# A change to a kernel

A Trainium2 kernel in Tile for eight cores. Each change is traced through the code before it is run; then its result is given, and at the end why.

## The inputs

From the reference program:

~~~python
kernel_name = 'mk_macaron_d1_jaxref_r8_d07b52'
~~~

The reference program's inputs, by name, type and shape, before any split over the cores:

~~~text
L0_attn_x: bfloat16 [4, 1024, 128]
L0_attn_w_qkv: bfloat16 [128, 384]
L0_attn_w_proj: bfloat16 [128, 128]
L0_ffn_router_w: bfloat16 [128, 14]
L0_ffn_rms_w: bfloat16 [14, 128]
L0_ffn_w1: bfloat16 [14, 128, 256]
L0_ffn_w2: bfloat16 [14, 256, 128]
L0_ffn_rms_w_s: bfloat16 [2, 128]
L0_ffn_w1_s: bfloat16 [2, 128, 256]
L0_ffn_w2_s: bfloat16 [2, 256, 128]
~~~

## The kernel

This version passes the check below. Lines that stand in the diff are not repeated here, as marked.

~~~python
import math
import ml_dtypes
import numpy as np
import concourse.bass as bass
from concourse import mybir
from concourse.libnrt import PhysicalAddress, get_dma_mask_from_physical, logical_to_physical_core_id
F32 = mybir.dt.float32
BF16 = mybir.dt.bfloat16
U32 = mybir.dt.uint32
ACT = mybir.ActivationFunctionType
ALU = mybir.AluOpType
AX = mybir.AxisListType
EPS = 1e-5
RMS_EPS = 1.1920929e-07
GATE_EPS = 1e-9
NODE = 128
CHIP = 8
H, DH = 16, 8
SCALE = DH ** -0.5
def input_shard_spec():
    return {"L0_attn_x": (("core_a", "core_b"), None, None)}
def _bf(a):
    return np.asarray(a, np.float32).astype(ml_dtypes.bfloat16)
def _split3(v):
    v = np.asarray(v, np.float64)
    hi = _bf(v).astype(np.float64)
    mid = _bf(v - hi).astype(np.float64)
    lo = _bf(v - hi - mid).astype(np.float64)
    return hi, mid, lo
def _tables():
    slopes = np.array([2.0 ** (-0.5 * (i + 1)) for i in range(H)]) / SCALE
    hi, mid, lo = _split3(slopes)
    kc = np.zeros((2, 128, 8, 2, 64), np.float32)
    qc = np.zeros((2, 128, 512), np.float32)
    mk = np.zeros((2, 128, 64), np.float32)
    sc = np.zeros((128, 8), np.float32)
    u = np.arange(512)
    for par in range(2):
        tok_own = 2 * u + par
        tok_peer = 2 * u + 1 - par
        for r in range(4):
            for s, tok in enumerate((tok_own, tok_peer)):
                t2 = tok.reshape(8, 64)
                for j in range(3):
                    kc[par, 32 * r + 8 + j, :, s, :] = 8 * (t2 // 8)
                    kc[par, 32 * r + 11 + j, :, s, :] = t2 % 8
            for j in range(2):
                qc[par, 32 * r + 14 + j] = 128 * (u // 64) + 64
        w = np.arange(64)
        ktok = np.concatenate([2 * w + par, 2 * w + 1 - par])
        qtok = 2 * w + par
        mk[par] = (ktok[:, None] <= qtok[None, :])
    for g in range(4):
        for r in range(4):
            h = 4 * g + r
            for j in range(2):
                sc[32 * r + 8 + 3 * j, g] = hi[h]
                sc[32 * r + 9 + 3 * j, g] = mid[h]
                sc[32 * r + 10 + 3 * j, g] = lo[h]
                sc[32 * r + 14 + j, 4 + g] = -(hi, mid)[j][h]
    return kc.reshape(2, 128, 1024), qc, mk, sc
def kernel(tc, ins, outs):
    nc = tc.nc
    x_in = ins["L0_attn_x"]
    out = outs[0]
    kc_np, qc_np, mk_np, sc_np = _tables()
    kc_d = nc.inline_tensor(_bf(kc_np), name="kc_tab")
    qc_d = nc.inline_tensor(_bf(qc_np), name="qc_tab")
    mk_d = nc.inline_tensor(_bf(mk_np), name="mk_tab")
    sc_d = nc.inline_tensor(sc_np, name="sc_tab")
    idf_d = nc.inline_tensor(np.eye(128, dtype=np.float32), name="idf_tab")
    idb_d = nc.inline_tensor(_bf(np.eye(128)), name="idb_tab")
    misc_np = np.zeros((128, 24), np.float32)
# ... lines 74 to 80 stand in the diff
        tc.sbuf_pool(name="big", bufs=1) as bp,
        tc.sbuf_pool(name="work", bufs=2) as wp,
# ... lines 83 to 91 stand in the diff
        nc.sync.dma_start(xt[:], xv[bass.ds(par, 1)].squeeze(0))
        rms_b = cp.tile([16, 128], BF16, name="rms_b")
        nc.scalar.dma_start(rms_b[0:2, :], ins["L0_ffn_rms_w_s"][:])
        nc.scalar.dma_start(rms_b[2:16, :], ins["L0_ffn_rms_w"][:])
        idb = cp.tile([128, 128], BF16, name="idb")
        nc.scalar.dma_start(idb[:], idb_d[:])
        w1 = bp.tile([128, 16, 256], BF16, name="w1")
        w2 = bp.tile([128, 16, 2, 128], BF16, name="w2")
        nc.scalar.dma_start(w1[:, 0:2], ins["L0_ffn_w1_s"][:].rearrange("e d f -> d e f"))
        misc = cp.tile([128, 24], F32, name="misc")
        nc.scalar.dma_start(misc[:], misc_d[:])
        idf = cp.tile([128, 128], F32, name="idf")
        nc.scalar.dma_start(idf[:], idf_d[:])
        nc.sync.dma_start(w1[:, 2:6], ins["L0_ffn_w1"][0:4].rearrange("e d f -> d e f"))
        rw_b = cp.tile([128, 14], BF16, name="rw_b")
        nc.scalar.dma_start(rw_b[:], ins["L0_ffn_router_w"][:])
        nc.scalar.dma_start(w2[:, 0:2], ins["L0_ffn_w2_s"][:].rearrange("e (p c) d -> p e c d", c=2))
        for a, b in ((4, 10), (10, 14)):
            nc.sync.dma_start(w1[:, 2 + a:2 + b], ins["L0_ffn_w1"][a:b].rearrange("e d f -> d e f"))
        for a, b in ((0, 4), (4, 10), (10, 14)):
            nc.sync.dma_start(w2[:, 2 + a:2 + b], ins["L0_ffn_w2"][a:b].rearrange("e (p c) d -> p e c d", c=2))
        wqkv = bp.tile([128, 3, 4, 4, 8], BF16, name="wqkv")
        nc.sync.dma_start(wqkv[:], ins["L0_attn_w_qkv"][:].rearrange("d (t g r k) -> d t g r k", t=3, g=4, r=4))
        wpj = bp.tile([128, 128], BF16, name="wpj")
        nc.sync.dma_start(wpj[:], ins["L0_attn_w_proj"][:])
        kc = bp.tile([128, 2, 512], BF16, name="kc")
        nc.sync.dma_start(kc[:], kc_d[:].rearrange("two p (s n) -> two p s n", s=2)[bass.ds(par, 1)].squeeze(0))
        qc = bp.tile([128, 512], BF16, name="qc")
        nc.sync.dma_start(qc[:], qc_d[:][bass.ds(par, 1)].squeeze(0))
        mk = cp.tile([128, 64], BF16, name="mk")
        nc.sync.dma_start(mk[:], mk_d[:][bass.ds(par, 1)].squeeze(0))
        sc = cp.tile([128, 8], F32, name="sc")
        nc.sync.dma_start(sc[:], sc_d[:])
        warm = cp.tile([128, 512], BF16, name="warm")
        nc.vector.memset(warm[:], 0.0)
# ... lines 127 to 135 stand in the diff
        wqa = bp.tile([128, 2, 4, 4, 32], BF16, name="wqa")
        vaug = bp.tile([128, 8, 16, 32], BF16, name="vaug")
        hown = bp.tile([128, 2, 256], BF16, name="hown")
        hpeer = bp.tile([128, 2, 256], BF16, name="hpeer")
        kaug = [bp.tile([128, 2, 512], BF16, name="kaug%d" % g) for g in range(4)]
        qaug = [bp.tile([128, 512], BF16, name="qaug%d" % g) for g in range(4)]
# ... lines 142 to 294 stand in the diff
        def engines(src, dst, n, skip=0):
            free = get_dma_mask_from_physical(src, dst)
            got = [e for e in range(16) if free >> e & 1][skip:skip + n]
            assert len(got) == n, (src, dst, free)
            return sum(1 << e for e in got)
        def send_peer(cc, s):
            for arm in tc.SwitchCoreId([mybir.EngineType.Pool], n=NODE):
                me = arm.pa.phys
                base = arm.logical - arm.logical % CHIP
                peer = phys(base + ((arm.logical % CHIP) ^ 1))
                pa = PhysicalAddress.from_phys(peer)
                cc.remote_dma(
                    hpeer[:, s], hown[:, s], remote_sem=cc.sems[s], pid=pa.pnc, routing_id=pa.rid,
                    dma_engine_mask=engines(me, peer, 8),
                )
            cc.wait_inc(cc.sems[s], 8, acquire=[hpeer[:, s]])
        def send_root(cc, s, fin):
            for arm in tc.SwitchCoreId([mybir.EngineType.Pool], n=NODE):
                me = arm.pa.phys
                rank = arm.logical % CHIP
                root = phys(arm.logical - rank)
                pa = PhysicalAddress.from_phys(root)
                for t in range(2):
                    cc.remote_dma(
                        obuf[:, 2 * s + t, rank // 2, rank % 2], fin[:, t], remote_sem=cc.sems[2 + s], pid=pa.pnc, routing_id=pa.rid,
                        dma_engine_mask=engines(me, root, 4, 4 * t),
                    )
                if rank == 0:
                    cc.wait_inc(cc.sems[2 + s], 64, acquire=[obuf[:, 2 * s:2 * s + 2]])
        def ho(s):
            return hown[:, s].rearrange("p (a n) -> p a n", a=4)
        def hp(s):
            return hpeer[:, s].rearrange("p (a n) -> p a n", a=4)
        def do_q(s, g):
            qp = pm.tile([128, 256], F32, name="qp", tag="m")
            nc.tensor.matmul(qp[:], wqa[:, 0, g].rearrange("d r k -> d (r k)"), hown[:, s], start=True, stop=True)
            nc.vector.scalar_tensor_tensor(qaug[g][:, 256 * s:256 * s + 256], qp[:], sc[:, g:g + 1], qc[:, 256 * s:256 * s + 256], ALU.add, ALU.add)
        def do_k(s, g):
            kp = pm.tile([128, 4, 2, 64], F32, name="kp", tag="m")
            wk = wqa[:, 1, g].rearrange("d r k -> d (r k)")
            nc.tensor.matmul(kp[:, :, 0], wk, ho(s), start=True, stop=True)
            nc.tensor.matmul(kp[:, :, 1], wk, hp(s), start=True, stop=True)
            nc.vector.scalar_tensor_tensor(kaug[g][:, s], kp[:].rearrange("p a b n -> p (a b n)"), sc[:, 4 + g:5 + g], kc[:, s], ALU.add, ALU.add)
        def do_v(s):
            wv = wqkv[:, 2].rearrange("d g r k -> d (g r k)")
            vp = pm.tile([128, 4, 16, 8], F32, name="vp", tag="m")
            for i, hx in enumerate((ho(s), hp(s))):
                for b in range(4):
                    nc.tensor.matmul(vp[64 * i:64 * i + 64, b].rearrange("p h k -> p (h k)"), hx[:, b], wv, start=True, stop=True, tile_position=(0, 64 * i))
            nc.vector.tensor_copy(vaug[:, 4 * s:4 * s + 4, :, 0:8].rearrange("p b h k -> p (b h) k"), vp[:].rearrange("p b h k -> p (b h) k"))
        def g_qk(s, gs, first_v=False):
            for n, g in enumerate(gs):
                if not (s and g < 0):
                    do_k(s, g)
                yield
                if first_v and n == 0:
                    do_v(s)
                    yield
        def g_q(s, gs):
            for g in gs:
                do_q(s, g)
                yield
        def s_units(s, gs):
            b = 4 * s
            units = []
            for g in gs:
                for rp in range(2):
                    if s:
                        units.append((rp, 512, [(g, 0, 0, 256, 0), (g, 1, 0, 256, 256)], False))
                        units.append((rp, 512, [(g, 2, 0, 256, 0), (g, 3, 0, 256, 256)], False))
                    units.append((rp, 512, [
                        (g, b, 0, 256, 192), (g, b + 3, 192, 64, 0), (g, b + 2, 128, 64, 64), (g, b + 1, 64, 64, 128),
                        (g, b + 2, 192, 64, 448)], True))
            for rp in range(2):
                units.append((rp, 256, [(gs[0], b + 1, 128, 128, 0), (gs[1], b + 1, 128, 128, 128)], False))
            return units
        def attention(hooks):
            units = []
            for s in range(2):
                for gs in ((0, 1), (2, 3)):
                    us = s_units(s, gs)
                    for n, u in enumerate(us):
                        units.append((s, gs, n, len(us), u))
            accs = {}
            done = {}
            seen = set()
# ... lines 381 to 405 stand in the diff
                    for j in range(2):
                        r = 2 * rp + j
                        ks = kaug[g][32 * r:32 * r + 16, kb // 4, 128 * (kb % 4):128 * (kb % 4) + 128]
                        nc.tensor.matmul(
                            S[:, j, o:o + w], ks, qaug[g][32 * r:32 * r + 16, 256 * s + q0:256 * s + q0 + w],
                            start=True, stop=True, tile_position=(32 * r, 0),
# ... lines 412 to 444 stand in the diff
            pp = pm.tile([128, 2, 128], F32, name="pp", tag="m")
            for t in range(2):
                nc.tensor.matmul(pp[:, t], oT[:, t], wpj[:], start=True, stop=True)
            nc.vector.tensor_tensor(x2[:, 2 * s:2 * s + 2], pp[:], x1[:, 2 * s:2 * s + 2], ALU.add)
            yield
        def chain(*gens):
            for g in gens:
                yield from g
        nc.gpsimd.memset(obuf[:], 0.0)
        ov = out[:].rearrange("b (t p q) d -> p t b (q d)", t=4, q=2)
        ENG = {mybir.EngineType.Activation, mybir.EngineType.PE, mybir.EngineType.DVE}
# ... lines 456 to 586 stand in the diff
                    else:
                        lag = min(n - 6, 5)
                    while len(held) > lag:
                        flush(held.pop(0))
                    if n < 8:
                        next(f, None)
                while held:
                    flush(held.pop(0))
            for s in range(2):
                send_root(cc, s, fin[s])
                for t in range(2 * s, 2 * s + 2):
                    nc.sync.dma_start(ov[:, t], obuf[:, t].rearrange("p b q d -> p b (q d)"))
~~~

## The check

Each version is built for the chip and then run in the instruction-level simulator with its race detector on. The run must end, and the outputs must be finite and agree with the reference within bounds. A version can fail by a data race, a semaphore race, a deadlock, NaN or inf, wrong values, a read of memory that it has not written, or a refusal by the build. The simulator fills memory that was never written with NaN and refuses most reads of bytes that still belong to an earlier tile. Tile gives a tile its slot at its first write; tiles of one tag take their slots in the order in which the code first writes them, while other ready work may be reordered; a deadlock over slots is found when the kernel is built.

## Change 1, to the kernel above

~~~diff
--- before.py
+++ after.py
@@ -74,7 +74,7 @@
     misc_np[:, 0:14] = np.arange(14)[None, :]
     misc_np[:, 16:20] = -0.5
     misc_d = nc.inline_tensor(misc_np, name="misc_tab")
-    gd = [nc.dram_tensor("gates_dram%d" % s, [14, 256], BF16) for s in range(4)]
+    gd = [nc.dram_tensor("gates_dram%d" % s, [14, n], BF16) for s, n in enumerate((512, 256, 256))]
     par = nc.sync.partition_id() % 2
     with (
         tc.sbuf_pool(name="const", bufs=1) as cp,
@@ -83,9 +83,9 @@
         tc.sbuf_pool(name="abuf", bufs=14) as ap_,
         tc.sbuf_pool(name="gbuf", bufs=4) as gp_,
         tc.sbuf_pool(name="pbuf", bufs=6) as pp_,
-        tc.psum_pool(name="pz", bufs=2) as pz,
-        tc.psum_pool(name="pacc", bufs=2) as pacc,
-        tc.psum_pool(name="pm", bufs=2) as pm,
+        tc.psum_pool(name="pz", bufs=3) as pz,
+        tc.psum_pool(name="pacc", bufs=1) as pacc,
+        tc.psum_pool(name="pm", bufs=1) as pm,
     ):
         xt = bp.tile([128, 4, 128], BF16, name="xt")
         xv = x_in[0].rearrange("(t p two) d -> two p t d", two=2, p=128)
@@ -127,9 +127,10 @@
         tl = cp.tile([128, 8], F32, name="tl")
         nc.vector.memset(tl[:], 0.0)
         nc.scalar.activation(tl[:], tl[:], ACT.Silu)
-        for _ in range(14):
-            wz = pz.tile([128, 512], F32, name="wz", tag="z")
-            nc.tensor.matmul(wz[:], warm[:, 0:128], warm[:], start=True, stop=True)
+        def warmup(n):
+            for _ in range(n):
+                wz = pz.tile([128, 512], F32, name="wz", tag="z")
+                nc.tensor.matmul(wz[:], warm[:, 0:128], warm[:], start=True, stop=True)
         rw32 = cp.tile([128, 14], F32, name="rw32")
         rmsT = cp.tile([128, 16], F32, name="rmsT")
         w1s = bp.tile([128, 16, 256], BF16, name="w1s")
@@ -142,153 +143,144 @@
         x1 = bp.tile([128, 4, 128], F32, name="x1")
         x2 = bp.tile([128, 4, 128], F32, name="x2")
         obuf = bp.tile([128, 4, 4, 2, 128], BF16, name="obuf")
-        neg = misc[:, 16:18]
         def prep_w1(e, eng):
             eng.tensor_scalar(w1s[:, e], w1[:, e], rmsT[:, e:e + 1], None, ALU.mult)
-        def ln_stats(src, s):
-            mv = wp.tile([128, 2, 2], F32, name="mv")
-            st = wp.tile([128, 2, 6], F32, name="st")
-            for t in range(2):
-                nc.vector.bn_stats(st[:, t], src[:, 2 * s + t])
-            for t in range(2):
+        def ln_stats(src, n):
+            mv = wp.tile([128, n, 2], F32, name="mv%d" % n)
+            st = wp.tile([128, n, 6], F32, name="st%d" % n)
+            for t in range(n):
+                nc.vector.bn_stats(st[:, t], src[:, t])
+            for t in range(n):
                 nc.vector.bn_aggr(mv[:, t], st[:, t])
             return mv
         class Pre:
             pass
-        def g_norm(p, src, s):
-            mv = ln_stats(src, s)
-            ab = wp.tile([128, 2, 2], F32, name="ab")
+        def g_norm(p, src, n, h32_eng):
+            mv = ln_stats(src, n)
+            ab = wp.tile([128, 2, n], F32, name="ab%d" % n)
             nc.vector.tensor_scalar(ab[:, 1], mv[:, :, 1], 1.0 + RMS_EPS, RMS_EPS * EPS, ALU.mult, ALU.add)
-            pw = wp.tile([128, 2, 2], F32, name="pw")
-            nc.gpsimd.tensor_tensor(pw[:, 1], ab[:, 1], neg, ALU.pow)
+            pw = wp.tile([128, 2, n], F32, name="pw%d" % n)
+            nc.gpsimd.tensor_tensor(pw[:, 1], ab[:, 1], misc[:, 16:16 + n], ALU.pow)
             nc.vector.tensor_scalar(ab[:, 0], mv[:, :, 1], EPS, None, ALU.add)
-            nc.gpsimd.tensor_tensor(pw[:, 0], ab[:, 0], neg, ALU.pow)
-            yield
-            xs = wp.tile([128, 2, 128], F32, name="xs")
-            tp = pm.tile([128, 2, 128], F32, name="tp", tag="m")
-            for t in range(2):
-                nc.vector.tensor_scalar(xs[:, t], src[:, 2 * s + t], mv[:, t, 0:1], pw[:, 1, t:t + 1], ALU.subtract, ALU.mult)
+            nc.gpsimd.tensor_tensor(pw[:, 0], ab[:, 0], misc[:, 16:16 + n], ALU.pow)
+            yield
+            xs = wp.tile([128, n, 128], F32, name="xs%d" % n)
+            for t in range(n):
+                nc.vector.tensor_scalar(xs[:, t], src[:, t], mv[:, t, 0:1], pw[:, 1, t:t + 1], ALU.subtract, ALU.mult)
+            yield
+            tp = pm.tile([128, n, 128], F32, name="tp%d" % n, tag="m")
+            for t in range(n):
                 nc.tensor.transpose(tp[:, t], xs[:, t], idf[:])
-            yield
-            p.h16 = wp.tile([128, 256], BF16, name="h16")
-            nc.vector.tensor_copy(p.h16[:], tp[:])
-            yield
-            p.h32 = wp.tile([128, 256], F32, name="h32")
-            nc.vector.tensor_copy(p.h32[:], tp[:])
-            p.ir = wp.tile([128, 2], F32, name="ir")
+            h16 = wp.tile([128, 128 * n], BF16, name="h16_%d" % n)
+            p.h16 = [h16[:, 256 * i:256 * i + 256] for i in range(n // 2)]
+            tpf = tp[:].rearrange("p t n -> p (t n)")
+            for i in range(n // 2):
+                nc.vector.tensor_copy(p.h16[i], tpf[:, 256 * i:256 * i + 256])
+            p.h32 = wp.tile([128, 128 * n], F32, name="h32_%d" % n)
+            if h32_eng is nc.scalar:
+                nc.scalar.activation(p.h32[:], tpf, ACT.Copy)
+            else:
+                nc.vector.tensor_copy(p.h32[:], tpf)
+            p.ir = wp.tile([128, n], F32, name="ir%d" % n)
             nc.vector.tensor_tensor(p.ir[:], pw[:, 0], ab[:, 1], ALU.mult)
             nc.vector.tensor_tensor(p.ir[:], p.ir[:], pw[:, 1], ALU.mult)
-        def g_gates(p, dram):
-            lp = pm.tile([128, 2, 14], F32, name="lp", tag="m")
-            for t in range(2):
+        def g_gates(p, n, dram):
+            W = lambda shape, dt, name: wp.tile(shape, dt, name="%s_%d" % (name, n))
+            lp = pm.tile([128, n, 14], F32, name="lp%d" % n, tag="m")
+            for t in range(n):
                 nc.tensor.matmul(lp[:, t], p.h32[:, 128 * t:128 * t + 128], rw32[:], start=True, stop=True)
-            lg = wp.tile([128, 2, 14], F32, name="lg")
-            nc.vector.tensor_tensor(lg[:], lp[:], p.ir[:].unsqueeze(2).to_broadcast([128, 2, 14]), ALU.mult)
-            m8 = wp.tile([128, 2, 8], F32, name="m8")
-            i8 = wp.tile([128, 2, 8], U32, name="i8")
-            for t in range(2):
+            lg = W([128, n, 14], F32, "lg")
+            nc.vector.tensor_tensor(lg[:], lp[:], p.ir[:].unsqueeze(2).to_broadcast([128, n, 14]), ALU.mult)
+            m8 = W([128, n, 8], F32, "m8")
+            i8 = W([128, n, 8], U32, "i8")
+            for t in range(n):
                 nc.vector.max(m8[:, t], lg[:, t])
-            ee = wp.tile([128, 2, 2, 14], F32, name="ee")
-            d = wp.tile([128, 2, 14], F32, name="d")
-            nc.vector.tensor_tensor(d[:], lg[:], m8[:, :, 0:1].to_broadcast([128, 2, 14]), ALU.subtract)
-            for t in range(2):
+            ee = W([128, n, 2, 14], F32, "ee")
+            d = W([128, n, 14], F32, "d")
+            nc.vector.tensor_tensor(d[:], lg[:], m8[:, :, 0:1].to_broadcast([128, n, 14]), ALU.subtract)
+            for t in range(n):
                 nc.vector.max_index(i8[:, t], m8[:, t], lg[:, t])
-            idx = wp.tile([128, 2, 2], F32, name="idx")
+            yield
+            th = W([128, n, 14], F32, "th")
+            nc.scalar.activation(th[:], d[:], ACT.Tanh, scale=0.5)
+            idx = W([128, n, 2], F32, "idx")
             nc.vector.tensor_copy(idx[:], i8[:, :, 0:2])
-            io = misc[:, 0:14].unsqueeze(1).to_broadcast([128, 2, 14])
-            o1 = wp.tile([128, 2, 14], F32, name="o1")
-            o2 = wp.tile([128, 2, 14], F32, name="o2")
-            nc.vector.tensor_tensor(o1[:], io, idx[:, :, 0:1].to_broadcast([128, 2, 14]), ALU.is_equal)
-            nc.vector.tensor_tensor(o2[:], io, idx[:, :, 1:2].to_broadcast([128, 2, 14]), ALU.is_equal)
+            io = misc[:, 0:14].unsqueeze(1).to_broadcast([128, n, 14])
+            o1 = W([128, n, 14], F32, "o1")
+            o2 = W([128, n, 14], F32, "o2")
+            nc.vector.tensor_tensor(o1[:], io, idx[:, :, 0:1].to_broadcast([128, n, 14]), ALU.is_equal)
+            nc.vector.tensor_tensor(o2[:], io, idx[:, :, 1:2].to_broadcast([128, n, 14]), ALU.is_equal)
+            yield
+            nc.vector.tensor_scalar(th[:], th[:], -1.0, 1.0, ALU.mult, ALU.add)
             nc.vector.tensor_tensor(o1[:], o1[:], o2[:], ALU.add)
-            yield
-            th = wp.tile([128, 2, 14], F32, name="th")
-            nc.scalar.activation(th[:], d[:], ACT.Tanh, scale=0.5)
-            yield
-            nc.vector.tensor_scalar(th[:], th[:], -1.0, 1.0, ALU.mult, ALU.add)
-            rc = wp.tile([128, 2, 14], F32, name="rc")
+            rc = W([128, n, 14], F32, "rc")
             nc.vector.reciprocal(rc[:], th[:])
-            nc.vector.tensor_scalar(ee[:, 0], rc[:], 2.0, -1.0, ALU.mult, ALU.add)
-            nc.vector.tensor_tensor(ee[:, 1], ee[:, 0], o1[:], ALU.mult)
-            sm = wp.tile([128, 2, 2], F32, name="sm")
+            nc.vector.tensor_scalar(ee[:, :, 0], rc[:], 2.0, -1.0, ALU.mult, ALU.add)
+            nc.vector.tensor_tensor(ee[:, :, 1], ee[:, :, 0], o1[:], ALU.mult)
+            yield
+            sm = W([128, n, 2], F32, "sm")
             nc.vector.tensor_reduce(sm[:], ee[:], AX.X, ALU.add)
-            dn = wp.tile([128, 2], F32, name="dn")
-            nc.vector.scalar_tensor_tensor(dn[:], sm[:, 0], GATE_EPS, sm[:, 1], ALU.mult, ALU.add)
+            dn = W([128, n], F32, "dn")
+            nc.vector.scalar_tensor_tensor(dn[:], sm[:, :, 0], GATE_EPS, sm[:, :, 1], ALU.mult, ALU.add)
             nc.vector.reciprocal(dn[:], dn[:])
-            if dram is None:
-                nc.vector.tensor_scalar(dn[:], dn[:], 0.5, None, ALU.mult)
-            p.gt = wp.tile([128, 2, 14], F32, name="gt")
-            nc.vector.tensor_tensor(p.gt[:], ee[:, 1], dn[:].unsqueeze(2).to_broadcast([128, 2, 14]), ALU.mult)
-            if dram is None:
-                return
-            gp = pm.tile([14, 2, 128], F32, name="gp", tag="m")
-            for t in range(2):
-                nc.tensor.transpose(gp[:, t], p.gt[:, t], idf[:])
-            yield
-            gT = wp.tile([14, 256], BF16, name="gT")
+            gt = W([128, n, 14], F32, "gt")
+            nc.vector.tensor_tensor(gt[:], ee[:, :, 1], dn[:].unsqueeze(2).to_broadcast([128, n, 14]), ALU.mult)
+            yield
+            gp = pm.tile([14, n, 128], F32, name="gp%d" % n, tag="m")
+            for t in range(n):
+                nc.tensor.transpose(gp[:, t], gt[:, t], idf[:])
+            gT = W([14, 128 * n], BF16, "gT")
             nc.vector.tensor_copy(gT[:], gp[:])
             nc.sync.dma_start(dram[:], gT[:])
-            p.G = wp.tile([128, 14, 256], BF16, name="G")
-            nc.sync.dma_start(p.G[:, 0:6], dram[0:6].partition_broadcast(128))
-            nc.sync.dma_start(p.G[:, 6:14], dram[6:14].partition_broadcast(128))
+            G = W([128, n // 2, 14, 256], BF16, "G")
+            for i in range(n // 2):
+                nc.sync.dma_start(G[:, i, 0:6], dram[0:6, 256 * i:256 * i + 256].partition_broadcast(128))
+                nc.sync.dma_start(G[:, i, 6:14], dram[6:14, 256 * i:256 * i + 256].partition_broadcast(128))
+            p.G = [G[:, i] for i in range(n // 2)]
         def run(*gens):
             for g in gens:
                 for _ in g:
                     pass
         def new_y():
-            return pacc.tile([128, 2, 128], F32, name="y", tag="acc")
-        def u_z(k, p):
+            return pacc.tile([128, 2, 2, 128], F32, name="y", tag="acc")
+        def u_z(k, h16):
             z = pz.tile([128, 2, 2, 256], F32, name="z", tag="z")
             for e in range(2):
                 for c in range(2):
-                    nc.tensor.matmul(z[:, e, c], w1s[:, 2 * k + e, c::2], p.h16[:], start=True, stop=True)
+                    nc.tensor.matmul(z[:, e, c], w1s[:, 2 * k + e, c::2], h16, start=True, stop=True)
             a = ap_.tile([128, 2, 2, 256], BF16, name="a")
             nc.scalar.activation(a[:], z[:], ACT.Silu)
             return a
-        def u_gate(k, p, a):
+        def u_gate(k, G, a, eng):
             if k == 0:
                 return a
             a2 = gp_.tile([128, 2, 2, 256], BF16, name="a2")
-            gv = p.G[:, 2 * k - 2:2 * k].unsqueeze(2).to_broadcast([128, 2, 2, 256])
-            nc.vector.tensor_tensor(a2[:], a[:], gv, ALU.mult)
+            gv = G[:, 2 * k - 2:2 * k].unsqueeze(2).to_broadcast([128, 2, 2, 256])
+            eng.tensor_tensor(a2[:], a[:], gv, ALU.mult)
             return a2
-        def u_y(k, a, y):
+        def u_y(k, a, y, first):
             for t in range(2):
                 for e in range(2):
                     for c in range(2):
                         nc.tensor.matmul(
                             y[:, t], a[:, e, c, 128 * t:128 * t + 128], w2[:, 2 * k + e, c],
-                            start=(k == 0 and t == 0 and e == 0 and c == 0), stop=(k == 7 and e == 1 and c == 1),
+                            start=(first and t == 0 and e == 0 and c == 0), stop=(k == 7 and e == 1 and c == 1),
                             skip_group_check=True,
                         )
-        def u_post(k, a, p, dst):
-            ye = pacc.tile([128, 2, 2, 128], F32, name="ye", tag="acc")
-            for t in range(2):
-                for e in range(2):
-                    for c in range(2):
-                        nc.tensor.matmul(
-                            ye[:, t, e], a[:, e, c, 128 * t:128 * t + 128], w2[:, 2 * k + e, c],
-                            start=(t == 0 and e == 0 and c == 0), stop=(c == 1), skip_group_check=True,
-                        )
-            return ye
-        def u_acc(k, ye, p, dst):
-            for t in range(2):
-                for e in range(2):
-                    g = 2 * k - 2 + e
-                    nc.vector.scalar_tensor_tensor(dst[:, t], ye[:, t, e], p.gt[:, t, g:g + 1], dst[:, t], ALU.mult, ALU.add)
         def g_attn_h(s):
-            mv = ln_stats(x1, s)
+            mv = ln_stats(x1[:, 2 * s:2 * s + 2], 2)
             va = wp.tile([128, 2], F32, name="va")
             nc.vector.tensor_scalar(va[:], mv[:, :, 1], EPS, None, ALU.add)
             rs = wp.tile([128, 2], F32, name="rs")
-            nc.gpsimd.tensor_tensor(rs[:], va[:], neg, ALU.pow)
+            nc.gpsimd.tensor_tensor(rs[:], va[:], misc[:, 16:18], ALU.pow)
             yield
             hn = wp.tile([128, 2, 128], BF16, name="hn")
+            for t in range(2):
+                nc.vector.tensor_scalar(hn[:, t], x1[:, 2 * s + t], mv[:, t, 0:1], rs[:, t:t + 1], ALU.subtract, ALU.mult)
+            yield
             tp = pm.tile([128, 256], BF16, name="tpb", tag="m")
             for t in range(2):
-                nc.vector.tensor_scalar(hn[:, t], x1[:, 2 * s + t], mv[:, t, 0:1], rs[:, t:t + 1], ALU.subtract, ALU.mult)
                 nc.tensor.transpose(tp[:, 128 * t:128 * t + 128], hn[:, t], idb[:])
-            yield
             nc.vector.tensor_copy(hown[:, s], tp[:])
         def phys(logical):
             return logical_to_physical_core_id(logical, 0, trn_type="TRN2")
@@ -381,25 +373,25 @@
             pend = []
             def pv(item):
                 s, gs, n, tot, (rp, wid, pieces, masked), P = item
-                for g in gs:
-                    if (s, g) not in accs:
-                        accs[(s, g)] = pacc.tile([128, 256], F32, name="acc", tag="acc")
+                if (s, gs[0]) not in accs:
+                    pair = pacc.tile([128, 2, 256], F32, name="acc", tag="acc")
+                    for n2, g in enumerate(gs):
+                        accs[(s, g)] = pair[:, n2]
                 for g, kb, q0, w, o in pieces:
                     for i in range(2):
                         r = 2 * rp + i
                         nc.tensor.matmul(
                             accs[(s, g)][32 * r:32 * r + 32, q0:q0 + w], vaug[:, kb, 4 * g + r], P[:, i, o:o + w],
-                            start=(s, g, r) not in seen, stop=(n >= tot - 2),
+                            start=(s, gs, r) not in seen, stop=(n >= tot - 2),
                             tile_position=(0, 32 * r), skip_group_check=True,
                         )
-                        seen.add((s, g, r))
+                        seen.add((s, gs, r))
                 if n == tot - 1:
                     for g in gs:
                         ab = wp.tile([128, 256], BF16, name="accs%d" % g)
-                        nc.vector.tensor_copy(ab[:], accs[(s, g)][:])
+                        nc.vector.tensor_copy(ab[:], accs[(s, g)])
                         done[(s, g)] = ab
             for i, (s, gs, n, tot, u) in enumerate(units):
-                hooks(i, done)
                 rp, wid, pieces, masked = u
                 S = pz.tile([128, 2, 512], F32, name="S", tag="z")
                 for g, kb, q0, w, o in pieces:
@@ -412,33 +404,30 @@
                         )
                 P = pp_.tile([128, 2, 512], BF16, name="P")
                 nc.scalar.activation(P[:, :, 0:wid], S[:, :, 0:wid], ACT.Exp, scale=SCALE)
+                hooks(i, done)
                 if masked:
                     v = P[:, :, 0:256].rearrange("p i (a n) -> p i a n", a=4)
                     nc.vector.tensor_tensor(v, v, mk[:].unsqueeze(1).unsqueeze(1).to_broadcast([128, 2, 4, 64]), ALU.mult)
                 pend.append((s, gs, n, tot, u, P))
-                if len(pend) > 2:
+                if len(pend) > 3:
                     pv(pend.pop(0))
             while pend:
                 pv(pend.pop(0))
             return done
         def g_out(s, done):
-            tps = []
+            tp = pm.tile([128, 2, 16, 32], BF16, name="otp", tag="m")
             for t in range(2):
-                tp = pm.tile([128, 16, 32], BF16, name="otp", tag="m")
                 for g in range(4):
-                    nc.tensor.transpose(tp[:, 4 * g:4 * g + 4].rearrange("p r k -> p (r k)"), done[(s, g)][:, 128 * t:128 * t + 128], idb[:])
-                tps.append(tp)
-            os_ = []
-            for t in range(2):
-                rec = wp.tile([128, 16, 1], F32, name="rec")
-                nc.vector.reciprocal(rec[:], tps[t][:, :, 8:9])
-                o_ = wp.tile([128, 16, 8], BF16, name="o_")
-                nc.vector.tensor_tensor(o_[:], tps[t][:, :, 0:8], rec[:].to_broadcast([128, 16, 8]), ALU.mult)
-                os_.append(o_)
+                    nc.tensor.transpose(tp[:, t, 4 * g:4 * g + 4].rearrange("p r k -> p (r k)"), done[(s, g)][:, 128 * t:128 * t + 128], idb[:])
+            rec = wp.tile([128, 2, 16, 1], F32, name="rec")
+            nc.vector.reciprocal(rec[:], tp[:, :, :, 8:9])
+            o_ = wp.tile([128, 2, 16, 8], BF16, name="o_")
+            nc.vector.tensor_tensor(o_[:], tp[:, :, :, 0:8], rec[:].to_broadcast([128, 2, 16, 8]), ALU.mult)
+            os_ = [o_[:, 0], o_[:, 1]]
             yield
             tq = pm.tile([128, 2, 128], BF16, name="tq", tag="m")
             for t in range(2):
-                nc.tensor.transpose(tq[:, t], os_[t][:].rearrange("p h k -> p (h k)"), idb[:])
+                nc.tensor.transpose(tq[:, t], os_[t].rearrange("p h k -> p (h k)"), idb[:])
             oT = wp.tile([128, 2, 128], BF16, name="oT")
             nc.vector.tensor_copy(oT[:], tq[:])
             yield
@@ -456,131 +445,108 @@
         with tc.collective(
             replica_groups=[list(range(8))], shared_outs=[hpeer[:], obuf[:]], sems=4,
         ) as cc:
-            PA, PB = Pre(), Pre()
+            p = Pre()
             with tc.manual_schedule(engines=ENG):
+                warmup(8)
                 rmp = pm.tile([128, 16], BF16, name="rmp", tag="m")
                 nc.tensor.transpose(rmp[:], rms_b[:], idb[0:16, 0:16])
+                warmup(5)
                 nc.vector.tensor_copy(rmsT[:], rmp[:])
-                nA, nB = g_norm(PA, xt, 0), g_norm(PB, xt, 1)
-                next(nA)
-                prep_w1(0, nc.vector)
-                prep_w1(1, nc.vector)
-                next(nB)
-                next(nA)
-                next(nA)
+                for e in range(4):
+                    nc.scalar.activation(w1s[:, e], w1[:, e], ACT.Copy, scale=rmsT[:, e:e + 1])
+                nn = g_norm(p, xt, 4, nc.scalar)
+                next(nn)
+                run(nn)
                 a = {}
-                a[0] = u_z(0, PA)
-                run(nA)
-                prep_w1(2, nc.vector)
-                prep_w1(3, nc.vector)
+                seq = [(s, k) for s in range(2) for k in range(8)]
+                def z_next():
+                    s, k = seq[len(a)]
+                    a[(s, k)] = u_z(k, p.h16[s])
+                z_next()
                 nc.vector.tensor_copy(rw32[:], rw_b[:])
-                a[1] = u_z(1, PA)
-                gA = g_gates(PA, None)
-                next(gA)
-                next(nB)
-                prep_w1(4, nc.vector)
-                prep_w1(5, nc.vector)
-                a[2] = u_z(2, PA)
-                next(gA)
-                next(nB)
-                run(nB)
-                prep_w1(6, nc.vector)
-                prep_w1(7, nc.vector)
+                gg = g_gates(p, 4, gd[0])
+                next(gg)
+                z_next()
+                for e in range(4, 8):
+                    prep_w1(e, nc.vector)
                 for e in range(8, 16):
                     prep_w1(e, nc.gpsimd)
-                y = new_y()
-                u_y(0, a[0], y)
-                a[3] = u_z(3, PA)
-                run(gA)
-                nc.vector.scalar_tensor_tensor(x1[:, 0:2], y[:], 0.5, xt[:, 0:2], ALU.mult, ALU.add)
-                ye = {1: u_post(1, a[1], PA, None)}
-                u_acc(1, ye[1], PA, x1[:, 0:2])
-                a[4] = u_z(4, PA)
-                gB = g_gates(PB, gd[1])
-                next(gB)
-                ye[2] = u_post(2, a[2], PA, None)
-                u_acc(2, ye[2], PA, x1[:, 0:2])
-                a[5] = u_z(5, PA)
-                next(gB)
-                ye[3] = u_post(3, a[3], PA, None)
-                a[6] = u_z(6, PA)
-                next(gB)
-                u_acc(3, ye[3], PA, x1[:, 0:2])
-                run(gB)
-                ye[4] = u_post(4, a[4], PA, None)
-                u_acc(4, ye[4], PA, x1[:, 0:2])
-                a[7] = u_z(7, PA)
-                b = {}
-                for k in (5, 6, 7):
-                    ye[k] = u_post(k, a[k], PA, None)
-                    u_acc(k, ye[k], PA, x1[:, 0:2])
-                    b[k - 5] = u_z(k - 5, PB)
+                next(gg)
+                z_next()
+                run(gg)
+                y = [None, None]
+                def y_one(s, k):
+                    if k == 0:
+                        y[s] = yy[:, s]
+                    eng = nc.vector
+                    u_y(k, u_gate(k, None if k == 0 else p.G[s], a[(s, k)], eng), y[s], (s, k) == (0, 0))
+                yy = new_y()
+                z_next()
+                y_one(0, 0)
+                while len(a) < 10:
+                    z_next()
+                y_one(1, 0)
+                for k in range(1, 8):
+                    y_one(0, k)
+                    if len(a) < 16:
+                        z_next()
                 nc.gpsimd.memset(wqa[:], 0.0)
                 for t in range(2):
                     nc.gpsimd.tensor_copy(wqa[:, t, :, :, 0:8], wqkv[:, t])
                 hA = g_attn_h(0)
+                nc.vector.scalar_tensor_tensor(x1[:, 0:2], y[0], 0.5, xt[:, 0:2], ALU.mult, ALU.add)
+                y_one(1, 1)
                 next(hA)
-                y = new_y()
-                u_y(0, b[0], y)
-                b[3] = u_z(3, PB)
+                y_one(1, 2)
                 next(hA)
+                y_one(1, 3)
                 run(hA)
-                b[4] = u_z(4, PB)
             send_peer(cc, 0)
             with tc.manual_schedule(engines=ENG):
                 nc.gpsimd.memset(vaug[:], 1.0)
-                for k in range(1, 4):
-                    u_y(k, u_gate(k, PB, b[k]), y)
-                    if k + 4 < 8:
-                        b[k + 4] = u_z(k + 4, PB)
-                    do_q(0, k - 1)
-                do_q(0, 3)
+                for k in range(4, 8):
+                    y_one(1, k)
+                    do_q(0, k - 4)
+                nc.vector.scalar_tensor_tensor(x1[:, 2:4], y[1], 0.5, xt[:, 2:4], ALU.mult, ALU.add)
+                hB = g_attn_h(1)
+                next(hB)
                 do_k(0, 0)
-                u_y(4, u_gate(4, PB, b[4]), y)
+                next(hB)
                 do_v(0)
-                u_y(5, u_gate(5, PB, b[5]), y)
+                run(hB)
                 do_k(0, 1)
-                for k in range(6, 8):
-                    u_y(k, u_gate(k, PB, b[k]), y)
-                nc.vector.scalar_tensor_tensor(x1[:, 2:4], y[:], 0.5, xt[:, 2:4], ALU.mult, ALU.add)
-                run(g_attn_h(1))
             send_peer(cc, 1)
             with tc.manual_schedule(engines=ENG):
                 p0, p1 = Pre(), Pre()
-                todo = {}
                 state = {}
                 def hooks(i, done):
-                    if i == 1:
-                        do_k(0, 2)
-                    elif i == 2:
-                        do_k(0, 3)
-                    elif 5 <= i < 9:
-                        do_q(1, i - 5)
-                    elif i == 9:
+                    if i < 2:
+                        do_k(0, 2 + i)
+                    elif 3 <= i < 7:
+                        do_q(1, i - 3)
+                    elif i == 8:
                         do_v(1)
-                    elif 10 <= i < 14:
-                        do_k(1, i - 10)
-                    elif i == 15:
-                        state["f"] = chain(g_out(0, done), g_norm(p0, x2, 0), iter([None]), g_gates(p0, gd[2]))
+                    elif 9 <= i < 13:
+                        do_k(1, i - 9)
+                    elif i == 16:
+                        state["f"] = chain(g_out(0, done), g_norm(p0, x2[:, 0:2], 2, nc.vector), g_gates(p0, 2, gd[1]))
                     if "f" in state:
                         next(state["f"], None)
                 done = attention(hooks)
                 run(state["f"])
-                f = chain(g_out(1, done), g_norm(p1, x2, 1), g_gates(p1, gd[3]))
+                f = chain(g_out(1, done), g_norm(p1, x2[:, 2:4], 2, nc.vector), g_gates(p1, 2, gd[2]))
                 fin = [wp.tile([128, 2, 128], BF16, name="fin") for _ in range(2)]
-                seq = [(0, k) for k in range(8)] + [(1, k) for k in range(8)]
-                ys = [None, None]
+                y2 = new_y()
                 P2 = (p0, p1)
                 held = []
                 def flush(item):
-                    s, k, a = item
-                    if ys[s] is None:
-                        ys[s] = new_y()
-                    u_y(k, u_gate(k, P2[s], a), ys[s])
+                    s, k, a_ = item
+                    G = None if k == 0 else P2[s].G[0]
+                    u_y(k, u_gate(k, G, a_, nc.vector), y2[:, s], (s, k) == (0, 0))
                     if k == 7:
-                        nc.vector.scalar_tensor_tensor(fin[s][:], ys[s][:], 0.5, x2[:, 2 * s:2 * s + 2], ALU.mult, ALU.add)
+                        nc.vector.scalar_tensor_tensor(fin[s][:], y2[:, s], 0.5, x2[:, 2 * s:2 * s + 2], ALU.mult, ALU.add)
                 for n, (s, k) in enumerate(seq):
-                    held.append((s, k, u_z(k, P2[s])))
+                    held.append((s, k, u_z(k, P2[s].h16[0])))
                     next(f, None)
                     if n < 8:
                         lag = 2
~~~

### Trace

1. Hunks in order.
 - `gd`: three DRAM tensors, [14,512], [14,256], [14,256].
 - Pools: `pz` 2→3, `pacc` 2→1, `pm` 2→1.
 - Warm-up becomes `warmup(n)`, on tag z.
 - `g_norm` and `g_gates` take `n` (4 or 2). `ee` becomes [128,n,2,14], and `G` gains a half index.
 - `u_post` and `u_acc` go; `new_y` holds two halves.
 - `pv`: one `pair` tile for two heads groups, with start keyed on (s, gs, r).
 - `hooks` moves after the exp; `pend` depth 2→3.
 - `g_out` uses one `otp` tile.
 - The main sequence is rewritten around `seq`, `z_next` and `y_one`.

2. PSUM space. A z slot holds z = 2·2·256·4 = 4096 B or S = 2·512·4 = 4096 B, which is two banks; three slots take 6. In `pacc`, y = 2·2·128·4 = 2048 B and pair = 2·256·4 = 2048 B: one bank. In `pm`, `tp4`, `gp4`, `kp`, `vp` and `otp` (2·16·32·2) are each 2048 B at most: one bank. 6+1+1 = 8, exactly the eight banks the Trainium skill's PSUM page gives.

3. Does one `pm` slot deadlock, by a tile held over a yield while another "m" tile is written?
 - `g_norm`: `tp` is created after the second yield, and both copies follow in the same segment.
 - `g_gates`: `lp` is read by `lg` before the first yield; `gp` is read by `gT` with no yield between.
 - `g_attn_h`: transposes and `tensor_copy(hown[:, s], tp[:])` share the last segment.
 - `g_out`: `otp` is read by `rec` and `o_` before the yield; `tq` and `pp` likewise.
 - `rmp` spans `warmup(5)`, but that writes tag z only.
 - `do_q`, `do_k` and `do_v` each read their tile at once.
 Every tile's last reader is coded before the next tile's first writer, so no cycle forms.

4. Does one `pacc` slot deadlock? `yy` is last read by the x1[:,2:4] update in the second block, before attention. The pairs follow (0,(0,1)), (0,(2,3)), (1,(0,1)), (1,(2,3)); at `n == tot - 1` both halves are copied out before the next unit's `pv` writes a new pair. `y2` is first written by `flush` after `attention` returns. Uses are sequential.

5. Written bits in the shared y bank. `y_one(0, 0)` issues first with `start` true only at t=e=c=0; this clears the whole bank on four quadrants. Its t=1 columns and later `y_one(1, 0)` find clear bits and overwrite; every later matmul adds. No second start occurs, so nothing is lost. `y2` follows the same order: `held` pops (0,0) first, (1,0) ninth. When VectorE reads y[0], PE next writes y[1] in the same bank; the two tiles are one tensor, and the same-bank pair on two engines is serialized by the bank tracker.

6. Written bits in the pair. Unit 0 (rp=0) starts quadrants 0 and 1 on the first piece only; the first rp=1 unit starts quadrants 2 and 3. Could g=1 inherit old bits? Its key (s,gs,r) is already in `seen`, so it does not start, but g=0's start cleared the whole bank for that quadrant, columns 256–511 included. Hence g=1 overwrites first and then adds. Under the old key (s,g,r) a second start would have cleared g=0's bits; the changed key avoids that. Masked pieces that re-touch columns add, as intended. The column tiles share row position 0, which the skill allows in one bank.

7. `a` lifetimes against 14 slots. Four `z_next` calls run before `y_one(0, 0)`, then growth to 10 with one consumed: 9 live. `y_one(1, 0)` needs seq index 8, present at length 10. After that 8 are live, and each k consumes one and makes one; k=6 makes number 16. No overflow. The gate buffers are read right away by `u_y`.

8. Weights before use. k=0,1 need experts 0–3, written on ScalarE before `g_norm`. k=2 needs 4 and 5, prepared on VectorE before the third `z_next`. Experts 8–15 on GpSimd are coded before k=4. `wqa` and `vaug` are filled before `do_q` and `do_v`.

9. Attention timing with hooks later. Groups occupy units 0–5, 6–11, 12–25, 26–39. `do_k(0,2)` and `do_k(0,3)` run at i=0,1, before S at 6. `do_q(1,g)` runs at 3–6, `do_v(1)` at 8, `do_k(1,g)` at 9–12. S at 12 reads group 0 of s=1, written at 3 and 9; group 3's kaug is written at i=12, read after 26. `pv(11)` runs at i=14, so `done` for s=0 is full before `g_out(0)` at 16. With `pend` four deep at most, six P slots suffice.

10. Are p1's values there in time? The chain has 3+2+4 yields, so ten `next` calls finish it. Two calls per trip end it at n=4; p1.h16 is read at n=8. p0 is completed by `run(state["f"])`.

11. Gate shapes. For n=4, `misc[:, 16:16 + n]` covers columns 16–19, all -0.5. `ee[:, :, 0]` is [128,n,14]; the X reduction gives `sm` [128,n,2], and `dn` uses sm0·eps + sm1, the same arithmetic. `gT` is [14,512], matching gd[0]; each half loads columns 256i to 256i+255 into [128,6,256] and [128,8,256]. Consumers index G[:, 2k-2:2k], up to 14. The DRAM write precedes its reads in code on the same tensor, and Tile traces that dependency.

12. Half scale: A formerly folded 0.5 into `dn`; now both halves apply 0.5 once in the x1 update. Correct.

13. Engines. GpSimd touches only SBUF (pow, prep, memset, copies). PSUM readers are ScalarE and VectorE, one PSUM input each. SBUF growth is mainly G_4 at 28 KiB; named buffers sum to roughly 160–180 KiB, below 208.

14. Weighing. The riskiest access is the second head group's accumulation into the shared pair bank; `start=(s, gs, r) not in seen` closes it. The one-slot `pm` is next, closed by segments that finish their reads before yielding. No fault was found, and the forecast is a pass.

Verdict before the run: it passes the check (chance of passing: 86 in 100).

### Result

The version passed the check.

## Why change 1 passed

A near version deadlocked:

~~~text
concourse.bass_interp.DeadlockException: Deadlock detected!
Tile vp_778 (needed by I-779, InstMatmult from kernel.py::333) is waiting for a slot of tag 'm' of pool 'pm' (bufs=1); all of that tag's slots are held by tpb_773.
If the tiles on a line above must be live at the same time, raise bufs= for their tag or give some of them another tag.
Core 0, ins I-780, InstMatmult from kernel.py::333 deadlocked waiting for instruction I-779, InstMatmult from kernel.py::333 to start in instruction I-780
Core 0, ins I-781, InstMatmult from kernel.py::333 deadlocked waiting for instruction I-779, InstMatmult from kernel.py::333 to start in instruction I-781
[cut]
~~~

From that version to this one (the hunks that bear on the fault; 14 others are left out):

~~~diff
--- before.py
+++ after.py
@@ -275,9 +276,10 @@
             yield
             hn = wp.tile([128, 2, 128], BF16, name="hn")
+            for t in range(2):
+                nc.vector.tensor_scalar(hn[:, t], x1[:, 2 * s + t], mv[:, t, 0:1], rs[:, t:t + 1], ALU.subtract, ALU.mult)
+            yield
             tp = pm.tile([128, 256], BF16, name="tpb", tag="m")
             for t in range(2):
-                nc.vector.tensor_scalar(hn[:, t], x1[:, 2 * s + t], mv[:, t, 0:1], rs[:, t:t + 1], ALU.subtract, ALU.mult)
                 nc.tensor.transpose(tp[:, 128 * t:128 * t + 128], hn[:, t], idb[:])
-            yield
             nc.vector.tensor_copy(hown[:, s], tp[:])
         def phys(logical):
~~~

The easiest place to break is the single `pm` slot: every tile of tag m shares `bufs=1`, so each must be fully read before the next is written. In the second scheduled block, `next(hB)` is followed by `do_v(0)` and then `run(hB)`. `do_v` writes `vp` on tag m.

In the near version, `g_attn_h` wrote `tpb` with its transposes, then yielded before `nc.vector.tensor_copy(hown[:, s], tp[:])`. Thus the code's first write of `vp` stood ahead of the copy that frees `tpb`. The message says it directly: `vp_778` waits for tag 'm' of 'pm' (bufs=1), held by `tpb_773`. The cycle likely closes on VectorE: the `vaug` copy of `vp` stands ahead of the `hown` copy inside `manual_schedule(engines=ENG)`; the message is cut before that.

Now the yield stands after the `hn` scaling, and the transposes and the copy share the last segment, run by `run(hB)` after `do_v(0)` has read `vp`. `hA` was safe either way, since only `y_one` calls, which use no m tile, came between. The rule comes from the message: tiles live together need separate slots.

On a chip. No chip run of this version is shown, and a pass in the simulator leaves that open.

The trace in hindsight. The forecast was right. Step 3 decided it: for `g_attn_h`, "transposes and `tensor_copy(hown[:, s], tp[:])` share the last segment" is the very property the near version lacked. Step 14 ranked `pm` only second.

Step 9 is false in "S at 12 reads group 0 of s=1, written at 3 and 9": unit 12 has kb 0 and 1, so it reads `qaug[0]` written at 3 and the s=0 half of `kaug[0]`; the half written at 9 is first read at unit 14.

Step 13 is false in "roughly 160–180 KiB": the buffers sum to about 191 KiB, still below 208.

Step 10 is inexact in "p0 is completed by `run(state["f"])`": that chain also ends at its tenth `next`, which the hooks make at i=25, so `run` finds nothing left to do.

The pass settles the slot order, when the kernel is built, and, in the simulator, the shared-bank starts.

To carry over. When a PSUM tag is cut to one slot in code built from interleaved generators, check for each yield whether a tile of that tag is still unread there and whether the code run in between writes another tile of the tag.
